# Start-up and hand-over rework: slot fill from a larger zero buffer, reordered small loads and router logits, and filler matmuls on the PE

A Trainium2 kernel in raw Bass, reviewed for correctness before it was run.

## The reference

~~~python
import numpy as np
import jax
import jax.numpy as jnp
def _softmax(x, axis=-1):
    return jax.nn.softmax(x, axis=axis)
def _gelu(x):
    return jax.nn.gelu(x, approximate=True)
def _silu(x):
    return jax.nn.silu(x)
def _sigmoid(x):
    return jax.nn.sigmoid(x)
def _layernorm(x, axis=-1, eps=1e-05):
    m = jnp.mean(x, axis=axis, keepdims=True)
    v = jnp.var(x, axis=axis, keepdims=True)
    return (x - m) / jnp.sqrt(v + eps)
def _scatter_add(tgt, idx, src, axis=0):
    return tgt.at[idx].add(src)
def _segment_sum(src, seg, n):
    return jax.ops.segment_sum(src, seg, n)
kernel_name = 'mk_macaron_d1_jaxref_r8_33ad34'
def setup_inputs(seed: int=0):
    np.random.seed(seed)
    _w = jnp.asarray
    def _L0_attn_setup():
        import jax, jax.numpy as jnp
        import numpy as np
        D_MODEL = 256
        NUM_HEADS = 16
        HEAD_DIM = D_MODEL // NUM_HEADS
        SCALE = HEAD_DIM ** (-0.5)
        ALPHA = 1.0
        key = jax.random.key(seed)
        ks = jax.random.split(key, 9)
        B, T = (2, 256)
        s = 0.02
        w = lambda k: jax.random.normal(k, (D_MODEL, D_MODEL), jnp.float32) * s
        b = lambda k: jax.random.normal(k, (D_MODEL,), jnp.float32) * s
        return {'x': jax.random.normal(ks[0], (B, T, D_MODEL), jnp.float32), 'q_w': w(ks[1]), 'q_b': b(ks[2]), 'k_w': w(ks[3]), 'k_b': b(ks[4]), 'v_w': w(ks[5]), 'v_b': b(ks[6]), 'o_w': w(ks[7]), 'o_b': b(ks[8])}
    _L0_attn_in = _L0_attn_setup()
    def _L0_ffn_setup():
        import jax, jax.numpy as jnp
        import numpy as np
        TOPK = 2
        NORM_TOPK = True
        SCALE = 1.0
        EPS = 1e-09
        key = jax.random.key(seed)
        ks = jax.random.split(key, 9)
        h, i, E = (256, 128, 16)
        std = 0.02
        return {'x': jax.random.normal(ks[0], (1, 256, h), jnp.float32), 'Wr': jax.random.normal(ks[1], (E, h), jnp.float32) * std, 'bias': jnp.zeros((E,), jnp.float32), 'Wg': jax.random.normal(ks[2], (E, h, i), jnp.float32) * std, 'Wu': jax.random.normal(ks[3], (E, h, i), jnp.float32) * std, 'Wd': jax.random.normal(ks[4], (E, i, h), jnp.float32) * std, 'sWg': jax.random.normal(ks[5], (h, i), jnp.float32) * std, 'sWu': jax.random.normal(ks[6], (h, i), jnp.float32) * std, 'sWd': jax.random.normal(ks[7], (i, h), jnp.float32) * std}
    _L0_ffn_in = _L0_ffn_setup()
    _d = {'L0_attn_x': _L0_attn_in['x'], 'L0_attn_q_w': _L0_attn_in['q_w'], 'L0_attn_q_b': _L0_attn_in['q_b'], 'L0_attn_k_w': _L0_attn_in['k_w'], 'L0_attn_k_b': _L0_attn_in['k_b'], 'L0_attn_v_w': _L0_attn_in['v_w'], 'L0_attn_v_b': _L0_attn_in['v_b'], 'L0_attn_o_w': _L0_attn_in['o_w'], 'L0_attn_o_b': _L0_attn_in['o_b'], 'L0_ffn_Wr': _L0_ffn_in['Wr'], 'L0_ffn_bias': _L0_ffn_in['bias'], 'L0_ffn_Wg': _L0_ffn_in['Wg'], 'L0_ffn_Wu': _L0_ffn_in['Wu'], 'L0_ffn_Wd': _L0_ffn_in['Wd'], 'L0_ffn_sWg': _L0_ffn_in['sWg'], 'L0_ffn_sWu': _L0_ffn_in['sWu'], 'L0_ffn_sWd': _L0_ffn_in['sWd']}
    _x0 = _d['L0_attn_x']
    _d['L0_attn_x'] = jax.random.normal(jax.random.fold_in(jax.random.key(seed), 1), (2, 512, 256), dtype=_x0.dtype)
    del _x0
    return _d
def reference(L0_attn_x, L0_attn_q_w, L0_attn_q_b, L0_attn_k_w, L0_attn_k_b, L0_attn_v_w, L0_attn_v_b, L0_attn_o_w, L0_attn_o_b, L0_ffn_Wr, L0_ffn_bias, L0_ffn_Wg, L0_ffn_Wu, L0_ffn_Wd, L0_ffn_sWg, L0_ffn_sWu, L0_ffn_sWd):
    def _L0_attn_ref(x, q_w, q_b, k_w, k_b, v_w, v_b, o_w, o_b):
        import jax, jax.numpy as jnp
        import numpy as np
        D_MODEL = 256
        NUM_HEADS = 16
        HEAD_DIM = D_MODEL // NUM_HEADS
        SCALE = HEAD_DIM ** (-0.5)
        ALPHA = 1.0
        B, T, D = x.shape
        H, HD = (NUM_HEADS, HEAD_DIM)
        def proj_split(w, bias):
            y = x @ w.T + bias
            return y.reshape(B, T, H, HD).transpose(0, 2, 1, 3).reshape(B * H, T, HD)
        Q = proj_split(q_w, q_b)
        K = proj_split(k_w, k_b)
        V = proj_split(v_w, v_b)
        S = jnp.einsum('hid,hjd->hij', K, Q) * SCALE
        idx = jnp.arange(T)
        delta = idx[:, None] - idx[None, :]
        decay = jnp.where(delta < 0, 0.0, -delta.astype(jnp.float32) ** ALPHA)
        S = jnp.where(delta < 0, -jnp.inf, S) + decay
        C = jax.nn.softmax(S, axis=-1)
        attn = jnp.einsum('hij,hjd->hid', C, V)
        attn = attn.reshape(B, H, T, HD).transpose(0, 2, 1, 3).reshape(B, T, D)
        return attn @ o_w.T + o_b
    def _L0_ffn_ref(x, Wr, bias, Wg, Wu, Wd, sWg, sWu, sWd):
        import jax, jax.numpy as jnp
        import numpy as np
        TOPK = 2
        NORM_TOPK = True
        SCALE = 1.0
        EPS = 1e-09
        b, s, h = x.shape
        E = Wr.shape[0]
        xt = x.reshape(b * s, h)
        logits = xt @ Wr.T + bias
        probs = jax.nn.softmax(logits, axis=-1)
        topk_val, topk_idx = jax.lax.top_k(probs, TOPK)
        if NORM_TOPK:
            w = topk_val / (jnp.sum(topk_val, axis=-1, keepdims=True) + EPS)
        else:
            w = topk_val
        w = w * SCALE
        g = jnp.einsum('th,ehi->tei', xt, Wg)
        u = jnp.einsum('th,ehi->tei', xt, Wu)
        y = jnp.einsum('tei,eih->teh', jax.nn.silu(g) * u, Wd)
        oh = jax.nn.one_hot(topk_idx, E, dtype=x.dtype)
        routed = jnp.einsum('tke,tk,teh->th', oh, w, y)
        shared = jax.nn.silu(xt @ sWg) * (xt @ sWu) @ sWd
        return (routed + shared).reshape(b, s, h)
    x = L0_attn_x
    x = x + 0.5 * _L0_ffn_ref(_layernorm(x, axis=-1), L0_ffn_Wr, L0_ffn_bias, L0_ffn_Wg, L0_ffn_Wu, L0_ffn_Wd, L0_ffn_sWg, L0_ffn_sWu, L0_ffn_sWd)
    x = x + _L0_attn_ref(_layernorm(x, axis=-1), L0_attn_q_w, L0_attn_q_b, L0_attn_k_w, L0_attn_k_b, L0_attn_v_w, L0_attn_v_b, L0_attn_o_w, L0_attn_o_b)
    x = x + 0.5 * _L0_ffn_ref(_layernorm(x, axis=-1), L0_ffn_Wr, L0_ffn_bias, L0_ffn_Wg, L0_ffn_Wu, L0_ffn_Wd, L0_ffn_sWg, L0_ffn_sWu, L0_ffn_sWd)
    return x
_drawn_inputs = setup_inputs
def setup_inputs(seed=0):
    import zlib
    import numpy as np
    out = dict(_drawn_inputs(seed))
    spreads = {'L0_ffn_bias': (0.0, 0.8)}
    factors = {'L0_attn_q_w': 8.0,
     'L0_attn_q_b': 64.0,
     'L0_attn_k_w': 8.0,
     'L0_attn_k_b': 22.548,
     'L0_attn_v_b': 8.0,
     'L0_attn_o_b': 2.954,
     'L0_ffn_Wr': 7.39,
     'L0_ffn_Wg': 6.784,
     'L0_ffn_Wu': 6.694,
     'L0_ffn_Wd': 6.69,
     'L0_ffn_sWg': 4.845,
     'L0_ffn_sWu': 4.753,
     'L0_ffn_sWd': 4.769}
    for name, (base, spread) in spreads.items():
        noise = np.random.default_rng([zlib.crc32(name.encode()), seed]).standard_normal(out[name].shape)
        drawn = base * np.exp(spread * noise) if base else spread * noise
        out[name] = jnp.asarray(drawn.astype(out[name].dtype))
    for name, factor in factors.items():
        out[name] = (out[name] * factor).astype(out[name].dtype)
    return out
~~~

## The kernel before

This version passed the check below.

Parts that the change does not touch are left out, as marked.

~~~python
from contextlib import ExitStack
import concourse.bass as bass
from concourse import mybir
ALU = mybir.AluOpType
ACT = mybir.ActivationFunctionType
AX = mybir.AxisListType
F32 = mybir.dt.float32
F32R = mybir.dt.float32r
BF16 = mybir.dt.bfloat16
I32 = mybir.dt.int32
U32 = mybir.dt.uint32
P = 128
NEG = -3.0e38
def macaron_kernel(nc, x, q_w, k_w, v_w, o_w, qk_b, v_b, o_b, r_w, r_b, experts, masks, out):
    B, SEQ, D = x.shape
    E = experts.shape[0] - 1
    F = experts.shape[2] // 6
    N = B * SEQ
    NT = N // P
    KT = D // P
    NP_ = NT // 2
    H, HD = 16, 16
    QT = SEQ // P
    NB = (2 * N + E * (P - 1)) // P
    G = 4
    NG = B * H // G
    RING = 4
    XRING = 8
    PEEL = 5
    EPS_LN, EPS_TOP = 1e-5, 1e-9
    WE = KT * 2 * F + D
    GU = 2 * F
    XW = D + 1
    NOWHERE = 1 << 29
    STK = 6 * HD
    STM = STK + 2
    STD = STM + 6
    VW = HD + 1
# ... lines 39 to 41 left out
    slots_x = nc.dram_tensor("slots_x", (NB * P, XW), F32, kind="Internal").ap()
    results = nc.dram_tensor("results", (2 * 2 * N, D), F32, kind="Internal").ap()
    parts_d = nc.dram_tensor("parts_d", (2, KT, B, 3, P, SEQ), BF16, kind="Internal").ap()
    with ExitStack() as ctx:
        def sb(name, shape, dt=F32, to=ctx):
            return to.enter_context(nc.sbuf_tensor(name, shape, dt))
        def sem(name):
            return ctx.enter_context(nc.semaphore(name))
        bank = [ctx.enter_context(nc.psum_tensor(f"bank{i}", [P, 512], F32)) for i in range(8)]
# ... lines 51 to 74 left out
        rows_q = sb("rows_q", [8, SEQ], BF16)
        qkb = sb("qkb", [P, 2, KT])
        vb = sb("vb", [P, D])
        ob = sb("ob", [P, D])
        rb = sb("rb", [P, E])
        dn = sb("dn", [P, E])
        kk = sb("kk", [P, NT])
# ... lines 82 to 91 left out
        bex = sb("bex", [1, NB])
        bexi = sb("bexi", [1, NB + 1], I32)
        slot = sb("slot", [P, 2, NT], U32)
        r1 = ExitStack()
        xnT = [sb(f"xnT_{i}", [P, KT, N], F32R, r1) for i in "hl"]
        r1.close()
        r1 = ExitStack()
        sb("below_wa", [P, 2 * KT * N], F32, r1)
        r0 = ExitStack()
        wa_raw = [sb(f"wa_raw{j}", [P, KT, D], F32, r0) for j in "qkv"]
        r0.close()
        wa_l = [sb(f"wa{j}_l", [P, KT, D], F32R, r1) for j in "qkv"]
        wa = [[sb(f"wa{j}_h", [P, KT, D], F32R, r1), wa_l[j]] for j in range(3)]
        r1.close()
        ct = [sb(f"ct{i}", [P, 1280]) for i in range(6)]
        r2 = ExitStack()
        r0 = ExitStack()
        place_k = sb("place_k", [6, SEQ], F32, r0)
        place_q = sb("place_q", [8, SEQ], F32, r0)
        r0.close()
        yg = [sb(f"yg{i}", [P, 2, D], F32, r2) for i in range(4)]
        r0 = ExitStack()
        yg += [sb(f"yg{i}", [P, 2, D], F32, r0) for i in range(4, NT)]
        r0.close()
        xb = [sb(f"xb{i}", [P, XW], F32, r2) for i in range(4)]
        yi = [sb(f"yi{i}", [P, 1], U32, r2) for i in range(2 * RING)]
        xT = [[sb(f"xT{j}_{i}", [P, KT, P], F32R, r2) for i in "hl"] for j in range(2)]
        sg = [sb(f"sg{i}", [P, F], F32, r2) for i in range(2)]
        hm = [sb(f"hm{i}", [P, F], F32, r2) for i in range(2)]
        hT = [[sb(f"hT{j}_{i}", [P, P], F32R, r2) for i in "hl"] for j in range(2)]
        ysb = [sb(f"ysb{i}", [P, D], F32, r2) for i in range(RING)]
        zeros = sb("zeros", [P, XW], F32, r2)
        lgT = sb("lgT", [E, N], F32, r2)
        lg = sb("lg", [P, NT, E], F32, r2)
        pr = sb("pr", [P, NT, E], F32, r2)
        tmp = sb("tmp", [P, NT, E], F32, r2)
        oh = sb("oh", [P, 2, NT, E], F32, r2)
        ohs = sb("ohs", [P, NT, E], BF16, r2)
        big = sb("big", [P, NB * E], F32, r2)
        iota_i = sb("iota_i", [P, 512], I32, r2)
        r2.close()
        r3 = ExitStack()
        sb("below_xo", [P, 4 * G * SEQ], BF16, r3)
        xo = [sb(f"xo_{i}", [P, KT, SEQ], F32R, r3) for i in "hl"]
        r3.close()
        stk_k, stk_q = [], []
        for i in range(3):
            stk_k.append(sb(f"stk_k{i}", [STD, G, SEQ], BF16))
            stk_q.append(sb(f"stk_q{i}", [STD, G, SEQ], BF16))
        r4 = ExitStack()
        negm = [sb(f"negm{i}", [P, 2, G * QT], BF16, r4) for i in range(2)]
        mmax = [sb(f"mmax{i}", [P, G * QT], F32, r4) for i in range(2)]
        mT = [sb(f"mT{i}", [2 * G * QT, P], BF16, r4) for i in range(2)]
        rc = sb("rc", [P, QT, G], F32, r4)
        r3 = ExitStack()
        pq = [sb(f"pq{i}", [P, 512], F32, r3) for i in range(2)]
        part = [sb(f"part{j}", [P, 3, SEQ], BF16, r3) for j in range(3)]
        for t in (0, NT // 2):
            part.append(xn[:, t:t + 4, :].rearrange("p t d -> p (t d)")[:, 0:3 * SEQ // 2].bitcast(BF16)
                        .rearrange("p (i t) -> p i t", i=3))
        r3.close()
        r3 = ExitStack()
        osb = [sb(f"osb{i}", [P, 512], F32, r3) for i in range(2)]
        wo_h = sb("wo_h", [P, KT, D], F32R, r3)
        r0 = ExitStack()
        wo_raw = sb("wo_raw", [P, KT, D], F32, r0)
        r0.close()
        wo = [wo_h, sb("wo_l", [P, KT, D], F32R, r3)]
        r3.close()
        r4.close()
        sb("below_v", [P, 3584], F32)
        r5 = ExitStack()
        V = sb("V", [P, NT, H * VW + 16], F32, r5)
        r5.close()
        xb += [sb(f"xb{i}", [P, XW]) for i in range(4, XRING)]
        s_x = [sem(f"s_x{r}") for r in range(NP_)]
        s_small = sem("s_small")
        s_rws = sem("s_rws")
        s_const = sem("s_const")
        s_w = [sem(f"s_w{q}") for q in range(E + 1)]
        s_whi = sem("s_whi")
        s_wlo_v = sem("s_wlo_v")
        s_rw = sem("s_rw")
        s_zero = sem("s_zero")
        s_fill = sem("s_fill")
        s_dv = sem("s_dv")
        s_pool = sem("s_pool")
        s_mv = sem("s_mv")
        s_dev = sem("s_dev")
        s_xn = sem("s_xn")
        s_tr = sem("s_tr")
        s_thi = sem("s_thi")
        s_tlo = sem("s_tlo")
        s_rt = sem("s_rt")
# ... lines 186 to 193 left out
        s_bex = sem("s_bex")
        s_sc = [sem(f"s_sc{i}") for i in range(4)]
        s_to = sem("s_to")
        s_xb = [sem(f"s_xb{i}") for i in range(XRING)]
# ... lines 198 to 253 left out
        EARLY = 8
        NJ = NT + NB
        t_tiles = [(0,), (3, 1), (2,)]
        ct_at = {0: 0, 3: 512, 1: 640, 2: 1024}
        LEAD = 6
# ... lines 259 to 261 left out
        NH = B * H
        def three(eng, to, xs, ws, ins):
            terms = [(k, a, b) for k in range(KT) for a, b in ((0, 0), (0, 1), (1, 0))] if ins is None else ins
            for i, (k, a, b) in enumerate(terms):
                mm = eng.matmul(to, xs(k, a), ws(k, b), start=i == 0, stop=i == len(terms) - 1)
            return mm
        turns = [(n, r) for n in (0, 1) for r in range(NT // 2)]
# ... lines 269 to 273 left out
        def turned(n, r, i):
            to, at = (xo, 2 * P * r) if n == 2 and r < 2 else (xnT, 2 * P * r)
            return to[i][:, :, at:at + 2 * P]
        def landed(f, b):
            r = b % XRING
# ... lines 279 to 283 left out
        @block.sync
        def _(sp):
            def load_x(r):
                sp.dma_start(res[:, 2 * r:2 * r + 2, :], x_v[:, 2 * r:2 * r + 2, :]).then_inc(s_x[r], 16)
            def load_expert(q):
                sp.dma_start(w_raw[:, order[q], :], experts[order[q]]).then_inc(s_w[q], 16)
            for r in range(NP_):
                load_x(r)
            sp.dma_start(rw_s[:], r_w).then_inc(s_rws, 16)
            sp.dma_start(rb[:], r_b.partition_broadcast(P)).then_inc(s_small, 16)
            sp.dma_start(qkb[:], qk_b).then_inc(s_small, 16)
            sp.dma_start(vb[:], v_b.partition_broadcast(P)).then_inc(s_small, 16)
            sp.dma_start(ob[:], o_b.partition_broadcast(P)).then_inc(s_small, 16)
            load_expert(0)
            sp.wait_ge(s_zero, 3)
            sp.dma_start(slots_x.rearrange("(p a) d -> p a d", p=P),
                         zeros[:, None, :].to_broadcast([P, NB, XW])).then_inc(s_fill, 16)
            at = SEQ + 1 + P
            sp.wait_ge(s_place, 2)
            for to in (place_k[0:3, :], place_q[5:8, :]):
                sp.dma_start(to[0:2, :], masks[0:2, at:at + SEQ]).then_inc(s_msk, 16)
                sp.dma_start(to[2:3, :], masks[6:7, at:at + SEQ]).then_inc(s_msk, 16)
            for q in range(1, EARLY + 3):
                load_expert(q)
            for q, (gate_sem, count) in zip(range(EARLY + 3, E + 1, 2), ((s_to, 2), (s_sc[0], 8 * NT), (s_to, 3))):
                sp.wait_ge(gate_sem, count)
                load_expert(q)
                load_expert(q + 1)
            def blocks(f):
                def load(b):
                    sp.dma_start(xb[b % XRING][:], slots_x[b * P:(b + 1) * P, :]).then_inc(s_xb[b % XRING], 16)
                for i in range(4):
                    sp.wait_ge(s_sc[i], 16 * NT // 2 * (f + 1))
                for b in range(XRING):
                    load(b)
# ... lines 319 to 326 left out
            def load_results(f):
# ... lines 328 to 330 left out
                for t in range(NT):
                    sp.dma_start(yg[t][:], rows_v[f, t]).then_inc(s_yg[t], 16)
            def attention():
                def store_parts(it):
# ... lines 335 to 355 left out
                def decay_rows(i):
                    for to, own in ((stk_k[i][STM:STD, :, :], rows_k), (stk_q[i][STK:STD, :, :], rows_q)):
                        n = own.shape[0]
                        sp.dma_start(to, own[:, None, :].to_broadcast([n, G, SEQ])).then_inc(s_dec, 16)
                def store_maxima(g):
                    sp.wait_ge(s_mts, g + 1)
# ... lines 362 to 388 left out
                sp.dma_start(out_v[:, t, :], res[:, t, :]).then_inc(s_out, 16)
            sp.wait_ge(s_out, 16 * NT)
        @block.gpsimd
        def _(pool):
            steps = [0]
            def link(ins):
                steps[0] += 1
                ins.then_inc(s_pool, 1)
                pool.wait_ge(s_pool, steps[0])
            pool.memset(eps[:], EPS_LN).then_inc(s_zero, 1)
            pool.memset(zeros[:, 0:D], 0.0).then_inc(s_zero, 1)
            pool.memset(zeros[:, D:XW].bitcast(I32), NOWHERE).then_inc(s_zero, 1)
            link(pool.memset(place_k[:], -1.0))
            link(pool.memset(place_q[:], 1.0))
            pool.affine_select(out=place_k[:], in_=place_k[:], compare_op=ALU.not_equal, fill=-1.0 * P, base=-5,
                               pattern=[[0, SEQ]], channel_multiplier=1).then_inc(s_place, 1)
            pool.affine_select(out=place_q[:], in_=place_q[:], compare_op=ALU.not_equal, fill=1.0 * P, base=-4,
                               pattern=[[0, SEQ]], channel_multiplier=1).then_inc(s_place, 1)
            link(pool.memset(ident[:], 0.0))
            pool.affine_select(out=ident[:], in_=ident[:], compare_op=ALU.not_equal, fill=1.0, base=0,
                               pattern=[[-1, P]], channel_multiplier=1).then_inc(s_const, 1)
            link(pool.iota(iota_i[:, 0:E], pattern=[[-1, E]], base=E, channel_multiplier=0))
            link(pool.tensor_copy(dn[:], iota_i[:, 0:E]))
# ... lines 412 to 418 left out
            link(pool.memset(ones_b[:], 1.0))
            link(pool.affine_select(out=below_b[:], in_=ones_b[:], compare_op=ALU.is_gt, fill=0.0, base=0,
                                    pattern=[[1, P]], channel_multiplier=-1))
            pool.tensor_copy(ident_b[:], ident[:]).then_inc(s_const, 1)
            link(pool.iota(to_row[:], pattern=[[P, 4 * NT]], base=0, channel_multiplier=1))
            link(pool.memset(hide[:], 0.0))
            pool.affine_select(out=hide[:], in_=hide[:], compare_op=ALU.is_ge, fill=NEG, base=0,
                               pattern=[[1, P]], channel_multiplier=-1).then_inc(s_hide, 1)
            def scatter(f):
                for k in range(2):
                    for half in range(2):
                        tiles = range(half * NT // 2, (half + 1) * NT // 2)
                        if k:
                            pool.wait_ge(s_sc[half], 16 * len(tiles) * (f + 1))
                        elif half == 0:
                            pool.wait_ge(s_xn, NP_ * (2 * f + 1))
                        pool.tensor_copy(xn[:, tiles[0]:tiles[-1] + 1, D].bitcast(I32),
                                         to_row[:, 2 * f + k, tiles[0]:tiles[-1] + 1]).then_inc(s_to, 1)
                        pool.wait_ge(s_to, 4 * f + 2 * k + half + 1)
                        pool.wait_ge(s_slot, 2 * f + k + 1)
                        if f == 0 and k == 0 and half == 0:
                            pool.wait_ge(s_fill, 16)
                        for t in tiles:
                            where = bass.IndirectOffsetOnAxis(ap=slot[:, k, t:t + 1], axis=0)
                            pool.indirect_dma_start(slots_x, where, xn[:, t, :], None)\
                                .then_inc(s_sc[2 * k + half], 16)
            def scatter_results(f):
                def step(b, live):
                    if live[0]:
                        pool.wait_ge(*landed(f, b))
                        pool.tensor_copy(yi[b % (2 * RING)][:], xb[b % XRING][:, D:XW].bitcast(U32)).then_inc(s_yi, 1)
                    if live[3]:
                        c = b - 3
                        pool.wait_ge(s_ye, f * NB + c + 1)
                        pool.wait_ge(s_yi, f * NB + c + 1)
                        where = bass.IndirectOffsetOnAxis(ap=yi[c % (2 * RING)][:], axis=0)
                        pool.indirect_dma_start(results, where, ysb[c % RING][:], None, bounds_check=4 * N - 1,
                                                oob_is_err=False).then_inc(s_ys[c % RING], 16)
                over_blocks(step)
            pool.wait_ge(s_small, 64)
            pool.tensor_scalar(qkb[:, 0, :], qkb[:, 0, :], HD ** -0.5, None, ALU.mult).then_inc(s_qkb, 1)
            scatter(0)
            scatter_results(0)
            pool.wait_ge(s_xt, NB)
            pool.memset(V[:], 1.0).then_inc(s_vone, 1)
            for it in range(8):
                pool.wait_ge(s_pm, it + 1)
                pool.tensor_tensor(part[it % 5][:, 2, :], pq[it % 2][:], part[it % 5][:, 1, :], ALU.subtract)\
                    .then_inc(s_pl, 1)
            for t in range(NT):
                pool.tensor_tensor(res[:, t, :], res[:, t, :], ob[:], ALU.add).then_inc(s_resb, 1)
# ... lines 470 to 475 left out
            pool.tensor_tensor(wo[1][:], raw, wo[0][:].bitcast(F32), ALU.subtract).then_inc(s_wo, 1)
            scatter(1)
            scatter_results(1)
        @block.scalar
        def _(act):
            loads = [0]
            def load_table(func):
                act.activation(warm[:, loads[0]:loads[0] + 1], eps[:], func)
                loads[0] += 1
            def split_high(q):
                act.wait_ge(s_w[q], 16)
                act.activation(wh[:, order[q], :], w_raw[:, order[q], :], ACT.Copy).then_inc(s_whi, 1)
            def deviation(n, r):
                act.wait_ge(s_mv, NP_ * n + r + 1)
                act.activation(dev[:, 2 * r:2 * r + 2], mv[:, 2 * r:2 * r + 2, 1], ACT.Sqrt, bias=eps[:])\
                    .then_inc(s_dev, 1)
            def turn_high(n, r):
                act.wait_ge(s_tr, number(n, r))
                src = turn_bank(n, r)[:].rearrange("p (k t) -> p k t", k=KT)
                act.activation(turned(n, r, 0), src, ACT.Copy).then_inc(s_thi, 1)
            def hidden(j, par, first):
# ... lines 497 to 508 left out
            def ffn(f):
# ... lines 510 to 527 left out
                def step(b, live):
                    j = f * NJ + NT + b
                    if live[0]:
                        act.wait_ge(s_xt, f * NB + b + 1)
                        if b < 2:
                            act.wait_ge(s_gu, j - 1)
                        act.activation(xT[b % 2][0][:], bank[b % 2][:, 0:D].rearrange("p (k t) -> p k t", k=KT),
                                       ACT.Copy).then_inc(s_xth, 1)
                    if live[1]:
                        hidden(j - 1, (j - 1) % 2, False)
                    if live[2]:
                        hidden_high(j - 2, j % 2, False)
                over_blocks(step)
                if f == 0:
                    for j in range(3):
                        act.wait_ge(s_was[j], 16)
                        act.activation(wa[j][0][:], wa_raw[j][:], ACT.Copy, scale=1.0 if j else HD ** -0.5)\
                            .then_inc(s_wah, 1)
            act.wait_ge(s_zero, 2)
            load_table(ACT.Sqrt)
            for r in range(NP_ + 2):
                if r < NP_:
                    deviation(0, r)
                if r == 2:
                    act.wait_ge(s_rws, 16)
                    act.activation(rw[0][:], rw_s[:], ACT.Copy).then_inc(s_rw, 1)
                if r >= 2:
                    turn_high(0, r - 2)
# ... lines 556 to 613 left out
            out_of_v(NG - 1)
            for turn in turns[10:14]:
                turn_high(*turn)
            logits_out(1, 0)
            for r in (2, 3):
# ... lines 619 to 624 left out
        def _(pe):
            def turn(n, r):
                if r >= 2 and n < 2:
                    pe.wait_ge(s_tlo, number(n, r - 2))
                for k in range(KT):
                    for t in range(2):
                        mm = pe.transpose(turn_bank(n, r)[:, (2 * k + t) * P:(2 * k + t + 1) * P],
                                          xn[:, 2 * r + t, k * P:(k + 1) * P], ident[:])
                mm.then_inc(s_tr, 1)
            def rows(t):
                return lambda k, a: xnT[a][:, k, t * P:(t + 1) * P]
            def gate_up(j, par, first, xs, ws):
                if not first:
                    pe.wait_ge(s_hm, j - 1)
                three(pe, bank[2 + par][:, 0:GU], xs, ws, None).then_inc(s_gu, 1)
            def hidden_turn(j, par, first):
                pe.wait_ge(s_hm, j + 1)
                if not first:
                    pe.wait_ge(s_htl, j - 1)
                pe.transpose(bank[4 + par][:, 0:P], hm[par][:], ident[:]).then_inc(s_ht, 1)
            def down(j, par, wd):
                pe.wait_ge(s_htl, j + 1)
                three(pe, bank[6 + par][:, 0:D], lambda k, a: hT[par][a][:], lambda k, b: wd(b),
                      [(0, 0, 0), (0, 0, 1), (0, 1, 0)]).then_inc(s_y, 1)
            def logits(n, r):
                pe.wait_ge(s_tlo, number(n, r))
                mm = three(pe, bank[4 + r // 2][0:E, r % 2 * 2 * P:(r % 2 + 1) * 2 * P],
                           lambda k, a: rw[a][:, k, :],
                           lambda k, b: xnT[b][:, k, 2 * r * P:2 * (r + 1) * P], None)
                if r % 2:
                    mm.then_inc(s_rt, 1)
# ... lines 656 to 660 left out
            def ffn(f):
# ... lines 662 to 666 left out
                mm.then_inc(s_cnt, 1)
                pe.matmul(bank[3][:, 0:NT * E], below_b[:], flat, start=True, stop=False, skip_group_check=True)
                for s in range(1, NT):
                    mm = pe.matmul(bank[3][:, s * E:NT * E], ones_b[:], flat[:, 0:(NT - s) * E], start=False,
                                   stop=s == NT - 1, skip_group_check=True)
                mm.then_inc(s_rk, 1)
                if f == 0:
# ... lines 674 to 677 left out
                for i in range(NT + 2):
# ... lines 679 to 683 left out
                    if 0 <= i - 2 < NT:
                        if i - 2 >= 2:
                            pe.wait_ge(s_ysh, f * NT + i - 3)
                        down(j - 2, j % 2, lambda b: (wh, wl)[b][:, E, KT * GU:WE])
                pe.wait_ge(s_ysh, (f + 1) * NT)
                if f == 0:
                    pe.wait_ge(s_wlo_v, E + 1)
                whl = [w[:].rearrange("p e n -> p (e n)") for w in (wh, wl)]
                at = {}
                pe.wait_ge(s_bex, f + 1)
                def step(b, live):
                    j, n = f * NJ + NT + b, f * NB + b
                    if b % RING == 0 and b < NB:
                        regs = [pe.alloc_register(f"expert{f}_{i}") for i in range(b, min(b + RING, NB))]
                        pe.load(regs, bexi[0:1, b:b + len(regs)])
                        for i, reg in enumerate(regs):
                            at[b + i] = pe.snap(reg, donate=True, min_val=0, max_val=(E - 1) * WE)
                    if live[0]:
                        pe.wait_ge(*landed(f, b))
                        if b < 2 and f:
                            pe.wait_ge(s_xtl, n - 1)
                        for k in range(KT):
                            mm = pe.transpose(bank[b % 2][:, k * P:(k + 1) * P],
                                              xb[b % XRING][:, k * P:(k + 1) * P], ident[:])
# ... lines 708 to 711 left out
                                lambda k, c: whl[c][:, bass.ds(at[b - 1] + k * GU, GU)])
                    if live[2]:
                        hidden_turn(j - 2, j % 2, b - 2 >= 2)
                    if live[3]:
                        if f or b >= 5:
                            pe.wait_ge(s_ye, n - 4)
                        down(j - 3, (j - 3) % 2, lambda c: whl[c][:, bass.ds(at[b - 3] + KT * GU, D)])
                over_blocks(step)
            pe.wait_ge(s_const, 1)
            for r in range(NP_):
                pe.wait_ge(s_xn, r + 1)
                turn(0, r)
            pe.wait_ge(s_rw, 2)
            pe.wait_ge(s_const, 2)
            for r in range(NP_):
                logits(0, r)
            for i in range(2):
                logits_turn(0, i)
            ffn(0)
            def v_products(tiles):
                for t in tiles:
                    if t >= QT:
                        pe.wait_ge(s_v, t - QT + 1)
                    three(pe, bank[v_bank[t]][:, 0:D], rows(t), lambda k, b: wa[2][b][:, k, :], None)\
                        .then_inc(s_vp, 1)
            def qk_product(it):
# ... lines 738 to 740 left out
                three(pe, bank[2 + it % 2][:], lambda k, a: wa[op][a][:, k, m * P:(m + 1) * P],
                      lambda k, b: xnT[b][:, k, c * SEQ:(c + 1) * SEQ], None).then_inc(s_qk, 1)
            def score(n, i):
                g, u, num = n // G, n % G, QT * n + QT - 1 - i
# ... lines 745 to 748 left out
                pe.matmul(bank[s_bank[num % 3]][:, 0:(i + 1) * P], stk_k[g % 3][0:STK, u, i * P:(i + 1) * P],
                          stk_q[g % 3][0:STK, u, 0:(i + 1) * P], start=True, stop=True).then_inc(s_s, 1)
            def scores_t(n, i):
                g, u = n // G, n % G
# ... lines 753 to 756 left out
                q, k = stk_q[g % 3], stk_k[g % 3]
                at, to, tiles = 0, bank[2 + i], t_tiles[i]
                for j in tiles:
                    pe.matmul(to[:, at:at + SEQ - j * P], q[:, u, j * P:(j + 1) * P], k[:, u, j * P:SEQ],
                              start=at == 0, stop=False, skip_group_check=True)
                    at += SEQ - j * P
                n_d = len(tiles)
                pe.matmul(to[:, 0:n_d * P], ident_b[:], hide[:, None, :].to_broadcast([P, n_d, P]), start=False,
                          stop=True, skip_group_check=True).then_inc(s_st, 1)
            def maxima_turn(g):
                pe.wait_ge(s_nm, g + 1)
                if g >= 3:
                    pe.wait_ge(s_att, g - 2)
                pe.transpose(bank[7][:].bitcast(BF16)[0:2 * G * QT, 0:P], negm[g % 2][:].rearrange("p a n -> p (a n)"),
                             ident_b[:]).then_inc(s_mt, 1)
            def times_v(g, j):
                c, hg = g // 4, g % 4
# ... lines 774 to 778 left out
                for u in range(G):
                    n, h = G * g + u, G * hg + u
                    mm = pe.matmul(bank[6][32 * u:32 * u + 32, lo:SEQ], V[:, c * QT + j, h * VW:h * VW + 32],
                                   ct[n % 6][:, at:at + SEQ - lo], start=j == 0, stop=j == QT - 1,
                                   skip_group_check=True)
                if j == QT - 1:
                    mm.then_inc(s_pv, 1)
            v_steps = {(0, 1): (0,), (0, 3): (1,), (1, 1): (2, 3)}
            def out_turn(g):
                pe.wait_ge(s_ot, g + 1)
                pe.wait_ge(s_mts, min(g + 3, NG))
                if g >= 1:
                    pe.wait_ge(s_att, g)
                for i in range(QT):
                    mm = pe.transpose(bank[7][:, i * P:(i + 1) * P], osb[g % 2][:, i * P:(i + 1) * P], ident[:])
                mm.then_inc(s_otr, 1)
            for r in range(2):
                pe.wait_ge(s_xn, NP_ + r + 1)
                turn(1, r)
            pe.wait_ge(s_wap, 3)
            pe.wait_ge(s_tlo, NP_ + 2)
            for r in (2, 3):
                qk_product(2 * r - 4)
                qk_product(2 * r - 3)
                pe.wait_ge(s_xn, NP_ + r + 1)
                turn(1, r)
            v_products(range(QT))
            pe.wait_ge(s_tlo, 2 * NP_)
            for it in (4, 5):
                qk_product(it)
# ... lines 809 to 817 left out
            def project(t):
                if t >= 2:
                    pe.wait_ge(s_res2, t - 1)
                own = (lambda k, a: xo[a][:, k, t * P:(t + 1) * P]) if t < QT else rows(t)
                three(pe, bank[o_bank[t // QT][t % 2]][:, 0:D], own, lambda k, b: wo[b][:, k, :], None)\
                    .then_inc(s_o, 1)
            for n in range(G - LEAD, NH + G):
# ... lines 825 to 837 left out
                if n == NH + 3:
                    pe.wait_ge(s_xn, 2 * NP_ + 1)
                    turn(3, 0)
                if n % G == 3 and n > G:
                    out_turn(n // G - 1)
                if n == NH - LEAD:
                    pe.wait_ge(s_att, 4)
                    pe.wait_ge(s_max, QT * NH)
                    for r in range(2):
                        turn(2, r)
                if n == NH - LEAD + 2:
                    pe.wait_ge(s_tlo, 2 * NP_ + 2)
                    pe.wait_ge(s_wo, 1)
                    project(0)
                    project(1)
                if n == NH - LEAD + 4:
                    project(2)
                    project(3)
            pe.wait_ge(s_xn, 2 * NP_ + 2)
            turn(3, 1)
            for r in (2, 3):
                pe.wait_ge(s_att, NG)
                if r == 3:
                    pe.wait_ge(s_res2, QT)
                turn(2, r)
            for r in (0, 1):
                logits(3, r)
            pe.wait_ge(s_tlo, number(2, 3))
            for t in range(QT, NT):
                project(t)
            logits_turn(1, 0)
            for r in (2, 3):
                pe.wait_ge(s_xn, 2 * NP_ + r + 1)
                turn(3, r)
            for r in (2, 3):
                logits(3, r)
            logits_turn(1, 1)
            ffn(1)
        @block.vector
        def _(dve):
            steps = [0]
            def link(ins):
# ... lines 880 to 894 left out
            def normal_rows(n, r):
                dve.wait_ge(s_dev, NP_ * n + r + 1)
                link(dve.reciprocal(rstd[:, 2 * r:2 * r + 2], dev[:, 2 * r:2 * r + 2]))
                for t in (2 * r, 2 * r + 1):
                    ins = dve.tensor_scalar(xn[:, t, 0:D], res[:, t, :], mv[:, t, 0:1], rstd[:, t:t + 1],
                                            ALU.subtract, ALU.mult)
                ins.then_inc(s_xn, 1)
            def turn_low(n, r):
                dve.wait_ge(s_thi, number(n, r))
                src = turn_bank(n, r)[:].rearrange("p (k t) -> p k t", k=KT)
                dve.tensor_tensor(turned(n, r, 1), src, turned(n, r, 0).bitcast(F32), ALU.subtract).then_inc(s_tlo, 1)
            def over_e(a):
                return a.unsqueeze(2).to_broadcast([P, NT, E])
            def over_t(a):
                return a[:, None, :].to_broadcast([P, NT, E])
            def route(f):
                dve.wait_ge(s_lr, 2 * f + 2)
                if f == 0:
                    dve.wait_ge(s_const, 2)
                    dve.wait_ge(s_small, 64)
                tt, red = dve.tensor_tensor, dve.tensor_reduce
                link(tt(lg[:], bank[6][:, 0:NT * E].rearrange("p (t e) -> p t e", e=E), over_t(rb[:]), ALU.add))
                link(red(mx[:], lg[:], AX.X, ALU.max))
                tt(lg[:], lg[:], over_e(mx[:]), ALU.subtract).then_inc(s_lg, 1)
                dve.wait_ge(s_ex, f + 1)
                for k in range(2):
                    src = pr
                    if k:
                        link(dve.scalar_tensor_tensor(out=lg[:].rearrange("p t e -> p (t e)"),
# ... lines 924 to 936 left out
                cnt = big[:, 0:E * NT].rearrange("p (e k) -> p e k", k=NT)
                link(tt(cnt, bank[4][:, 0:E].unsqueeze(2).to_broadcast([P, E, NT]),
                        kk[:, None, :].to_broadcast([P, E, NT]), ALU.is_gt))
                link(red(nblk[:], cnt, AX.X, ALU.add))
                before = big[:, 0:E * E].rearrange("p (e g) -> p e g", g=E)
                link(tt(before, nblk[:, None, :].to_broadcast([P, E, E]), lt[:], ALU.mult))
                link(red(base[:], before, AX.X, ALU.add))
                dve.wait_ge(s_rk, f + 1)
# ... lines 945 to 953 left out
                with nc.allow_low_precision(reason="sums of whole numbers, exact in float32"):
                    link(red(bex[:], ends, AX.X, ALU.add))
                dve.tensor_scalar(bexi[:, 0:NB], bex[:], float(WE), None, ALU.mult).then_inc(s_bex, 1)
                link(tt(top[:], top[:], rsum[:, None, :].to_broadcast([P, 2, NT]), ALU.mult))
                link(tt(fst[:], top[:, 0, :], top[:, 1, :], ALU.add))
# ... lines 959 to 1011 left out
            def combine(f, r, ks=(0, 1)):
                for k in ks:
                    for t in (2 * r, 2 * r + 1):
                        if k == 0:
                            dve.wait_ge(s_yg[t], 16 * (f + 1))
                        else:
                            dve.wait_ge(s_cm0, NT * f + t + 1)
                        dve.scalar_tensor_tensor(out=res[:, t, :], in0=yg[t][:, k, :],
                                                 scalar=gate[:, k, t:t + 1], in1=res[:, t, :], op0=ALU.mult,
                                                 op1=ALU.add).then_inc((s_cm0, s_cmb)[k], 1)
            def loaded(r):
                dve.wait_ge(s_x[r], 16)
            def router_low():
                dve.wait_ge(s_rw, 1)
                dve.tensor_tensor(rw[1][:], rw_s[:], rw[0][:].bitcast(F32), ALU.subtract).then_inc(s_rw, 1)
            for r in range(NP_ + 2):
                if r < NP_:
                    loaded(r)
                    statistics(r)
                if 1 <= r <= NP_:
                    normal_rows(0, r - 1)
                if r == NP_:
                    router_low()
                if r >= 2:
                    turn_low(0, r - 2)
            split_low(0)
            ffn(0)
            def part_rest(it):
                m, op = it // 2 % 2, it % 2
                dve.wait_ge(s_ph, it + 1)
                if it >= 2:
                    dve.wait_ge(s_pl, it - 1)
                dve.scalar_tensor_tensor(out=pq[it % 2][:], in0=bank[2 + it % 2][:], scalar=qkb[:, op, m:m + 1],
                                         in1=part[it % 5][:, 0, :], op0=ALU.add, op1=ALU.subtract)\
                    .then_inc(s_pr, 1)
            def v_rows(tiles):
                for t in tiles:
                    dve.wait_ge(s_vp, t + 1)
                    to = V[:, t, 0:H * VW].rearrange("p (h w) -> p h w", w=VW)[:, :, 0:HD]
                    dve.tensor_tensor(to, bank[v_bank[t]][:, 0:D].rearrange("p (h w) -> p h w", w=HD),
                                      vb[:].rearrange("p (h w) -> p h w", w=HD), ALU.add).then_inc(s_v, 1)
            combine(0, 0)
# ... lines 1054 to 1166 left out
_INS = ["x", "q_w", "k_w", "v_w", "o_w", "qk_b", "v_b", "o_b", "r_w", "r_b", "experts", "masks"]
# ... lines 1168 to 1184 left out
def kernel(**inputs):
# ... lines 1186 to 1203 left out
    for name in _INS:
        arrays[f"in_{name}"] = v = np.ascontiguousarray(given[name])
        args.append(nc.dram_tensor(f"in_{name}", v.shape, mybir.dt.from_np(v.dtype), kind="ExternalInput").ap())
    args.append(nc.dram_tensor("out", given["x"].shape, F32, kind="ExternalOutput").ap())
# ... lines 1208 to 1211 left out
~~~

## The change

The change shortens the kernel's start and keeps the tensor engine's clock warm across waits. A larger `zeros` buffer, aliased onto space the attention weights use later, is set by VectorE and fills `slots_x` in three contiguous DMAs. Small loads that are needed late go behind that fill, with semaphores of their own for `eps` and `rb`. The router logits interleave with the first transposes, and `keep_busy` issues matmuls with unused results before the block loop, before the attention projections and near the last transposes.

~~~diff
--- before.py
+++ after.py
@@ -102,8 +102,12 @@
         r0.close()
         wa_l = [sb(f"wa{j}_l", [P, KT, D], F32R, r1) for j in "qkv"]
         wa = [[sb(f"wa{j}_h", [P, KT, D], F32R, r1), wa_l[j]] for j in range(3)]
         r1.close()
+        r6 = ExitStack()
+        sb("below_zeros", [P, 2 * KT * N], F32, r6)
+        zeros = sb("zeros", [P, 11, XW], F32, r6)
+        r6.close()
         ct = [sb(f"ct{i}", [P, 1280]) for i in range(6)]
         r2 = ExitStack()
         r0 = ExitStack()
         place_k = sb("place_k", [6, SEQ], F32, r0)
@@ -119,9 +123,8 @@
         sg = [sb(f"sg{i}", [P, F], F32, r2) for i in range(2)]
         hm = [sb(f"hm{i}", [P, F], F32, r2) for i in range(2)]
         hT = [[sb(f"hT{j}_{i}", [P, P], F32R, r2) for i in "hl"] for j in range(2)]
         ysb = [sb(f"ysb{i}", [P, D], F32, r2) for i in range(RING)]
-        zeros = sb("zeros", [P, XW], F32, r2)
         lgT = sb("lgT", [E, N], F32, r2)
         lg = sb("lg", [P, NT, E], F32, r2)
         pr = sb("pr", [P, NT, E], F32, r2)
         tmp = sb("tmp", [P, NT, E], F32, r2)
@@ -172,8 +175,10 @@
         s_whi = sem("s_whi")
         s_wlo_v = sem("s_wlo_v")
         s_rw = sem("s_rw")
         s_zero = sem("s_zero")
+        s_eps = sem("s_eps")
+        s_rb = sem("s_rb")
         s_fill = sem("s_fill")
         s_dv = sem("s_dv")
         s_pool = sem("s_pool")
         s_mv = sem("s_mv")
@@ -289,16 +294,17 @@
                 sp.dma_start(w_raw[:, order[q], :], experts[order[q]]).then_inc(s_w[q], 16)
             for r in range(NP_):
                 load_x(r)
             sp.dma_start(rw_s[:], r_w).then_inc(s_rws, 16)
-            sp.dma_start(rb[:], r_b.partition_broadcast(P)).then_inc(s_small, 16)
+            sp.dma_start(rb[:], r_b.partition_broadcast(P)).then_inc(s_rb, 16)
+            load_expert(0)
+            rows_of = slots_x.rearrange("(p a) d -> p a d", p=P)
+            sp.wait_ge(s_zero, 2)
+            for a, n in ((0, 11), (11, 10), (21, 10)):
+                sp.dma_start(rows_of[:, a:a + n, :], zeros[:, 0:n, :]).then_inc(s_fill, 16)
             sp.dma_start(qkb[:], qk_b).then_inc(s_small, 16)
             sp.dma_start(vb[:], v_b.partition_broadcast(P)).then_inc(s_small, 16)
             sp.dma_start(ob[:], o_b.partition_broadcast(P)).then_inc(s_small, 16)
-            load_expert(0)
-            sp.wait_ge(s_zero, 3)
-            sp.dma_start(slots_x.rearrange("(p a) d -> p a d", p=P),
-                         zeros[:, None, :].to_broadcast([P, NB, XW])).then_inc(s_fill, 16)
             at = SEQ + 1 + P
             sp.wait_ge(s_place, 2)
             for to in (place_k[0:3, :], place_q[5:8, :]):
                 sp.dma_start(to[0:2, :], masks[0:2, at:at + SEQ]).then_inc(s_msk, 16)
@@ -394,11 +400,9 @@
             def link(ins):
                 steps[0] += 1
                 ins.then_inc(s_pool, 1)
                 pool.wait_ge(s_pool, steps[0])
-            pool.memset(eps[:], EPS_LN).then_inc(s_zero, 1)
-            pool.memset(zeros[:, 0:D], 0.0).then_inc(s_zero, 1)
-            pool.memset(zeros[:, D:XW].bitcast(I32), NOWHERE).then_inc(s_zero, 1)
+            pool.memset(eps[:], EPS_LN).then_inc(s_eps, 1)
             link(pool.memset(place_k[:], -1.0))
             link(pool.memset(place_q[:], 1.0))
             pool.affine_select(out=place_k[:], in_=place_k[:], compare_op=ALU.not_equal, fill=-1.0 * P, base=-5,
                                pattern=[[0, SEQ]], channel_multiplier=1).then_inc(s_place, 1)
@@ -436,9 +440,9 @@
                                          to_row[:, 2 * f + k, tiles[0]:tiles[-1] + 1]).then_inc(s_to, 1)
                         pool.wait_ge(s_to, 4 * f + 2 * k + half + 1)
                         pool.wait_ge(s_slot, 2 * f + k + 1)
                         if f == 0 and k == 0 and half == 0:
-                            pool.wait_ge(s_fill, 16)
+                            pool.wait_ge(s_fill, 48)
                         for t in tiles:
                             where = bass.IndirectOffsetOnAxis(ap=slot[:, k, t:t + 1], axis=0)
                             pool.indirect_dma_start(slots_x, where, xn[:, t, :], None)\
                                 .then_inc(s_sc[2 * k + half], 16)
@@ -454,11 +458,11 @@
                         where = bass.IndirectOffsetOnAxis(ap=yi[c % (2 * RING)][:], axis=0)
                         pool.indirect_dma_start(results, where, ysb[c % RING][:], None, bounds_check=4 * N - 1,
                                                 oob_is_err=False).then_inc(s_ys[c % RING], 16)
                 over_blocks(step)
-            pool.wait_ge(s_small, 64)
+            scatter(0)
+            pool.wait_ge(s_small, 48)
             pool.tensor_scalar(qkb[:, 0, :], qkb[:, 0, :], HD ** -0.5, None, ALU.mult).then_inc(s_qkb, 1)
-            scatter(0)
             scatter_results(0)
             pool.wait_ge(s_xt, NB)
             pool.memset(V[:], 1.0).then_inc(s_vone, 1)
             for it in range(8):
@@ -542,9 +546,9 @@
                     for j in range(3):
                         act.wait_ge(s_was[j], 16)
                         act.activation(wa[j][0][:], wa_raw[j][:], ACT.Copy, scale=1.0 if j else HD ** -0.5)\
                             .then_inc(s_wah, 1)
-            act.wait_ge(s_zero, 2)
+            act.wait_ge(s_eps, 1)
             load_table(ACT.Sqrt)
             for r in range(NP_ + 2):
                 if r < NP_:
                     deviation(0, r)
@@ -630,8 +634,12 @@
                     for t in range(2):
                         mm = pe.transpose(turn_bank(n, r)[:, (2 * k + t) * P:(2 * k + t + 1) * P],
                                           xn[:, 2 * r + t, k * P:(k + 1) * P], ident[:])
                 mm.then_inc(s_tr, 1)
+            def keep_busy(to, n):
+                for _ in range(n):
+                    pe.matmul(to[:], ident_b[:], below_b[:, None, :].to_broadcast([P, QT, P]), start=True, stop=True,
+                              skip_group_check=True)
             def rows(t):
                 return lambda k, a: xnT[a][:, k, t * P:(t + 1) * P]
             def gate_up(j, par, first, xs, ws):
                 if not first:
@@ -690,8 +698,10 @@
                     pe.wait_ge(s_wlo_v, E + 1)
                 whl = [w[:].rearrange("p e n -> p (e n)") for w in (wh, wl)]
                 at = {}
                 pe.wait_ge(s_bex, f + 1)
+                pe.wait_ge(s_sc[3], 8 * NT * (f + 1))
+                keep_busy(bank[5], 6)
                 def step(b, live):
                     j, n = f * NJ + NT + b, f * NB + b
                     if b % RING == 0 and b < NB:
                         regs = [pe.alloc_register(f"expert{f}_{i}") for i in range(b, min(b + RING, NB))]
@@ -717,14 +727,20 @@
                             pe.wait_ge(s_ye, n - 4)
                         down(j - 3, (j - 3) % 2, lambda c: whl[c][:, bass.ds(at[b - 3] + KT * GU, D)])
                 over_blocks(step)
             pe.wait_ge(s_const, 1)
-            for r in range(NP_):
+            for r in range(2):
                 pe.wait_ge(s_xn, r + 1)
                 turn(0, r)
+            pe.wait_ge(s_const, 2)
             pe.wait_ge(s_rw, 2)
-            pe.wait_ge(s_const, 2)
-            for r in range(NP_):
+            logits(0, 0)
+            pe.wait_ge(s_xn, 3)
+            turn(0, 2)
+            logits(0, 1)
+            pe.wait_ge(s_xn, 4)
+            turn(0, 3)
+            for r in (2, 3):
                 logits(0, r)
             for i in range(2):
                 logits_turn(0, i)
             ffn(0)
@@ -791,11 +807,14 @@
                     pe.wait_ge(s_att, g)
                 for i in range(QT):
                     mm = pe.transpose(bank[7][:, i * P:(i + 1) * P], osb[g % 2][:, i * P:(i + 1) * P], ident[:])
                 mm.then_inc(s_otr, 1)
+            pe.wait_ge(s_yg[0], 16)
+            keep_busy(bank[5], 7)
             for r in range(2):
                 pe.wait_ge(s_xn, NP_ + r + 1)
                 turn(1, r)
+                keep_busy(bank[5], 4)
             pe.wait_ge(s_wap, 3)
             pe.wait_ge(s_tlo, NP_ + 2)
             for r in (2, 3):
                 qk_product(2 * r - 4)
@@ -866,8 +885,9 @@
             for t in range(QT, NT):
                 project(t)
             logits_turn(1, 0)
             for r in (2, 3):
+                keep_busy(bank[7], 4)
                 pe.wait_ge(s_xn, 2 * NP_ + r + 1)
                 turn(3, r)
             for r in (2, 3):
                 logits(3, r)
@@ -910,9 +930,9 @@
             def route(f):
                 dve.wait_ge(s_lr, 2 * f + 2)
                 if f == 0:
                     dve.wait_ge(s_const, 2)
-                    dve.wait_ge(s_small, 64)
+                    dve.wait_ge(s_rb, 16)
                 tt, red = dve.tensor_tensor, dve.tensor_reduce
                 link(tt(lg[:], bank[6][:, 0:NT * E].rearrange("p (t e) -> p t e", e=E), over_t(rb[:]), ALU.add))
                 link(red(mx[:], lg[:], AX.X, ALU.max))
                 tt(lg[:], lg[:], over_e(mx[:]), ALU.subtract).then_inc(s_lg, 1)
@@ -1023,18 +1043,20 @@
                 dve.wait_ge(s_x[r], 16)
             def router_low():
                 dve.wait_ge(s_rw, 1)
                 dve.tensor_tensor(rw[1][:], rw_s[:], rw[0][:].bitcast(F32), ALU.subtract).then_inc(s_rw, 1)
+            dve.memset(zeros[:, :, 0:D], 0.0).then_inc(s_zero, 1)
+            dve.memset(zeros[:, :, D:XW].bitcast(I32), NOWHERE).then_inc(s_zero, 1)
             for r in range(NP_ + 2):
                 if r < NP_:
                     loaded(r)
                     statistics(r)
                 if 1 <= r <= NP_:
                     normal_rows(0, r - 1)
-                if r == NP_:
-                    router_low()
                 if r >= 2:
                     turn_low(0, r - 2)
+                if r == 2:
+                    router_low()
             split_low(0)
             ffn(0)
             def part_rest(it):
                 m, op = it // 2 % 2, it % 2
~~~

## The check

The check is the build for the chip, then a run in the instruction-level simulator with its race detector on. The run must end, and the outputs must be finite and agree with the reference within bounds. The ways it can end:

A. it passes
B. a data race: two accesses to the same memory (SBUF, PSUM or DRAM) that nothing orders, a PSUM bank conflict among them
C. a semaphore race: a wait that different increments can meet, or an increment or clear that is not ordered with a wait and can change what the wait sees
D. deadlock or hang: instructions wait on each other for ever, whether the build finds the cycle, the simulator stops, or the run times out
E. NaN or inf turns up in an output or on the way
F. wrong values: finite, but they differ from the reference by more than the check allows
G. a read of memory that was never written or still holds another tile's data, or an access out of bounds
H. the build refuses the kernel: no space, an operand or instruction that the hardware rules do not allow, or a check of the builder such as low-precision accumulation
I. the chip stops the program with an error

## The review, before the run

Constants: N=1024, NT=8, KT=2, NP_=4, QT=4, E=16, NB=31, XW=257, NG=8.

**Aliased `zeros`.** `below_zeros` takes 2·2·1024·4 = 16384 bytes, exactly the two `xnT` tensors, so the first transposes do not touch `zeros`. `zeros` is 11·257·4 = 11308 bytes, at 16384..27692 from that base. It lies over `wa_raw`, `wa_l`, `wa_h` and `ct[3..5]`.
- Writers: two VectorE memsets covering disjoint bytes, each incrementing `s_zero`. SP waits for 2.
- Readers: three fills, 11+10+10 = 31 = NB rows per partition, adding 48 to `s_fill`. Pool waits for 48.
- Reuse: the shown SP code loads no `wa_raw` before the gates `(s_to, 2)`, `(s_sc[0], 8 * NT)`, `(s_to, 3)`. Pool raises those only after its `s_fill` wait, so a later SP load is ordered. The load itself is not shown.
- `NOWHERE` is 2^29, exact in fp32, so the int32 memset on VectorE is safe.

**Shifted r2 layout.** Without the old `zeros`, `lgT` moves down 1056 bytes, to 24960. It now lies over `mT`, `rc` (24832..25408) and `osb`. For f=1, ScalarE writes `lgT` after `logits(3, ·)`, which PE issues after `pe.wait_ge(s_att, NG)`. Those buffers are finished by then. `lg`, `pr`, `oh` and `big` over `wo` follow `s_lr`, which comes after every `project` in PE order.

**Small loads.** `s_small` now counts qkb, vb, ob = 48, and Pool waits 48. `rb` has `s_rb`, 16 against 16. VectorE no longer waits on `s_small` directly. Its use of `vb` and `qkb` follows `combine`, which waits on `s_yg`. That depends on result scatters Pool issued after its `s_small` wait. `eps` has `s_eps`, 1 against 1.

**Early PE order.** `logits(0, 0)` needs `s_rw` 2 and the first `s_tlo`.
- ScalarE at r=2 copies `rw`, then does `turn_high(0, 0)`. VectorE at r=2 does `normal_rows(0, 1)`, `turn_low(0, 0)`, `router_low`.
- PE has issued turns 0 and 1 by then, so there is no cycle.
- `turn(0, 2)` and `turn(0, 3)` keep their `s_tlo` waits. Transpose order is unchanged, so `number` still matches.
- Logits groups close before the next opens in the bank.

**`keep_busy` operands.** `ident_b` and `below_b` are complete at `s_const` 2, which PE waited on. The [P,4,P] broadcast against 512 columns has the same form as the existing `hide` matmul. The result fills one bank and is never read.

**Bank 5 in `ffn`.** Its last readers are the hidden-transpose consumers. The final `down` of the shared loop waits `s_htl`, raised by VectorE after ScalarE's high part. `pe.wait_ge(s_sc[3], 8 * NT * (f + 1))` matches 4·16 per call. SP's block loads need that count anyway, so it adds no deadlock.

**Bank 5 after `ffn(0)`.** The last `down` again proves the reads are over. `s_yg[0]` ≥ 16 is already needed by the later `s_xn` wait. Products that use the bank next are written by the same PE in order.

**Bank 7 near the end.** This deserves the least trust. `keep_busy(bank[7], 4)` has no wait of its own.
- `out_turn` reads are finished by `s_att` NG and the maxima by `s_mts`, so the attention uses are closed.
- Projections 6 and 7 may still be unread in `o_bank[1]`, and the second filler follows `turn(3, 2)`. It is safe only if neither `o_bank[1]` nor `turn_bank(3, 2)` is bank 7. Those tables are not shown.
- Logits hold 4 and 5, and the turned logits hold 6. That leaves 0, 1, 2, 3 and 7 as likely banks for projections and transposes. Naming 7 here, where the other places name 5, suggests the table was consulted.

**Numerics.** The router split and logits arithmetic are unchanged. Filler matmuls use finite constants with `start=True`, and later groups in those banks start afresh.

Chances: A 0.80, B 0.09, C 0.02, D 0.03, E 0.01, F 0.02, G 0.01, H 0.02, I 0.00.

Forecast: A

## The result

The version passed the check. It also gave the right result on a Trainium2 chip.

## Which parts matter

Each of these was run through the same check:

- the change without its part at lines 293 to 400 (from `sp.dma_start(rb[:], r_b.partition_broadcast(P)).then_inc(s_small, 16)`) of the kernel before: was refused by the build ("ValueError: Cannot broadcast to fewer dimensions /   line 1231, in kernel: macaron_kernel(nc, *args) /   line 289, in macaron_kernel: @block.sync")
- the change without its part at lines 440 to 546 (from `pool.wait_ge(s_fill, 16)`) of the kernel before: failed with a data race ("RaceCondition: Single-core race (core 0) / READ(eps) without proper synchronization with prior op WRITE(eps) which is Pool instruction #5, but this READ is only synchronized with Pool instructions through #4. / Prior Instruction I-408 :  PL Memset out=[dt.float32@eps_set:[[1, 128], [1, 1]]] mode=Const constant=925353388  update:S[s_eps]++1")

## Why

Both runs with a part left out failed, so at least those two parts have to travel with the rest. No run isolates the fillers, the logits order or the shifted layout.

**`eps` and `s_zero`.** Before, Pool raised `s_zero` for `eps` and for the two memsets of `zeros`, and ScalarE waited `act.wait_ge(s_zero, 2)`. Now VectorE raises `s_zero` twice, and Pool raises `s_eps` after `pool.memset(eps[:], EPS_LN)`.

The old ScalarE wait would therefore be met by VectorE alone. The run that kept the lines at 440 to 546 shows this: "READ(eps) without proper synchronization with prior op WRITE(eps)". The line `act.wait_ge(s_eps, 1)` closes it.

That variant also kept `pool.wait_ge(s_small, 64)` against a new total of 48. It would have hung there, but the race was reported first.

**Fill and scatter.** Three fills of 11, 10 and 10 rows per partition cover NB = 31 and add 48. Pool waits `pool.wait_ge(s_fill, 48)` before the first scatter.

A wait of 16 would not prove that any fill had landed. A late fill could then overwrite a scattered token with zeros and `NOWHERE` (the run that kept lines 440 to 546 held this wait but stopped earlier, so this was not seen). The DMA page of the Trainium skill says an intermediate semaphore value does not tell which bytes have arrived.

The run that kept lines 293 to 400 was refused: "Cannot broadcast to fewer dimensions". With `zeros` three-dimensional, the old `zeros[:, None, :].to_broadcast([P, NB, XW])` has four dimensions for three. That run stopped before any semaphore was tested.

**Where `zeros` lies.** `below_zeros` is 16384 bytes, the size of both `xnT` tensors. Without it, `zeros` would lie under `xnT`, which ScalarE and VectorE write at start with no wait on `s_fill`. That would be a race with the fills (not run). The later users of these bytes, the `wa` tensors and `ct[3..5]`, are first written in lines partly left out. If SP issues the `wa_raw` loads after its printed gates, they follow Pool's `s_fill` wait. For the rest, the evidence is that the race detector reported nothing.

**Early logits.** PE stands at `pe.wait_ge(s_rw, 2)` before `turn(0, 2)`. VectorE runs `router_low` at r = 2, after `turn_low(0, 0)`, which needs no transpose but the first.

Had `router_low` come after `turn_low(0, 2)`, the order would close a cycle. VectorE would wait for ScalarE's high part, ScalarE for `turn(0, 2)`, and PE, standing before that turn, for `router_low` (not run).

Logits 0 and 1 write bank 4, and logits 2 and 3 write bank 5. In the earlier version `logits(0, 0)` could run while turns 2 and 3 were still unread. Its pass suggests that turns 2 and 3 do not use bank 4; it does not settle bank 5 for turn 2.

**Fillers.** In `ffn`, bank 5 is free because the last `down` of the shared loop waits `pe.wait_ge(s_htl, j + 1)`. The same wait, at the end of the block loop, serves the first seven fillers before attention. The four after each `turn(1, r)` also need that turn to use another bank, and that table is not printed. The added wait on `s_sc[3]` asks 64·(f+1), which four scatters of 16 per call supply. SP's block loads need the same count, so no new cycle arises. The operands are complete at `s_const` 2.

**Bank 7.** `keep_busy(bank[7], 4)` has no wait of its own. The pass shows no conflict there, but `turn_bank` and `o_bank` are left out, so the printed lines do not show why. Nothing shows what time the fillers save.

## On a chip

The version gave the right result on a Trainium2 chip, so the simulator's verdict holds there for that run. The PSUM page of the Trainium skill says two engines in one bank and quadrant at once raise an error and can corrupt data, so the fillers rest on bank choices partly left out above. Nothing shown tells whether they keep the PE clock high.

## The review in hindsight

The forecast was right. The main work was counting each changed semaphore against its waits: `s_zero` 2, `s_small` 48, `s_fill` 48, `s_rb` 16, `s_eps` 1, and placing `zeros` at byte 16384 beside `xnT`. The two runs with a part left out show that the new view of `zeros` in the fill and the `eps` wait must go with the rest; they do not test the other counts or the placement.

Two weak spots remain. Bank 7 was closed with "Naming 7 here, where the other places name 5, suggests the table was consulted", which infers from a choice of number and orders nothing. The review did label it the least trusted place and said that the tables were not printed.

The `eps` hand-over got only a count. The old ScalarE wait of 2 would have been satisfied by the two VectorE memsets, and a run showed that as the race. The review named VectorE as the engine that now raises `s_zero`, but did not join that to the old wait for `eps`; doing so would have made the count an argument.

## What to carry to other kernels

When an initialisation moves to another engine, list every wait on its old semaphore and ask which engine's increments can now meet it. The number may still be reached while the write that the waiter needs is no longer covered, as the `eps` run shows. When a tensor gains a dimension, revisit every view of it, since an old broadcast can stop the build. When one DMA becomes several on one semaphore, wait for the full sum.
